# A change to a kernel

A Trainium2 kernel in raw Bass. Each change is traced through the code before it is run; then its result is given, and at the end why.

## The inputs

From the reference program:

~~~python
kernel_name = 'mk_gnn_preln_d4_gnn_r8_08e29d'
~~~

The reference program's inputs, by name, type and shape:

~~~text
x: float32 [12500, 16]
src: int32 [412500]
dst: int32 [412500]
edge_attr_16: float32 [412500, 16]
edge_type_8: int32 [412500]
edge_type_90: int32 [412500]
L0_gnn_W1: float32 [16, 96]
L0_gnn_a_src1: float32 [3, 32]
L0_gnn_a_dst1: float32 [3, 32]
L0_gnn_b1: float32 [96]
L0_gnn_W2: float32 [96, 32]
L0_gnn_a_src2: float32 [1, 32]
L0_gnn_a_dst2: float32 [1, 32]
L0_gnn_b2: float32 [32]
L0_gnn_Wf: float32 [32, 16]
L0_gnn_bf: float32 [16]
L1_gnn_W1: float32 [8, 16, 16]
L1_gnn_root1: float32 [16, 16]
L1_gnn_b1: float32 [16]
L1_gnn_W2: float32 [8, 16, 16]
L1_gnn_root2: float32 [16, 16]
L1_gnn_b2: float32 [16]
L2_gnn_W1: float32 [64, 32]
L2_gnn_b1: float32 [64]
L2_gnn_W2: float32 [16, 64]
L2_gnn_b2: float32 [16]
L3_gnn_Ws: float32 [16, 16]
L3_gnn_Wa: float32 [1, 48]
L3_gnn_weight: float32 [30, 16, 16]
L3_gnn_w_comp: float32 [90, 30]
~~~

## The kernel

This version passes the check below. Parts that the changes do not touch are left out, as marked.

~~~python
from contextlib import ExitStack
import numpy as np
import concourse.bass as bass
from concourse import mybir
F32 = mybir.dt.float32
BF16 = mybir.dt.bfloat16
F16 = mybir.dt.float16
I16 = mybir.dt.int16
I32 = mybir.dt.int32
ALU = mybir.AluOpType
ACT = mybir.ActivationFunctionType
AX = mybir.AxisListType
P = 128
N, FD = 12500, 16
# ... lines 15 to 17 left out
J = 52
# ... lines 19 to 29 left out
NPE = 20
JP = J - NPE
QC = 4
NQ = NPE // QC
NLO, LOW = 7, 896
NHI = -(-NT // NLO)
# ... lines 36 to 43 stand in the diff
        self.nc, self.name, self.stack, self.sems = nc, name, ExitStack(), []
        self.credits = []
    def __enter__(self):
        return self
# ... lines 48 to 51 left out
    def sem(self, name, credit=0):
        s = self.nc.alloc_semaphore(f"{self.name}_{name}")
        self.sems.append(s)
        if credit:
            self.credits.append((s, credit))
        return s
    def grant(self, eng):
        for s, credit in self.credits:
            eng.sem_inc(s, credit)
# ... lines 61 to 65 left out
class Order:
    def __init__(self, eng, sem, base=0):
        self.eng, self.sem, self.base, self.n = eng, sem, base, 0
# ... lines 69 to 71 left out
    def link(self, ins):
        self.step(ins)
        self.eng.wait_ge(self.sem, self.base + self.n)
# ... lines 75 to 91 left out
        stored, iotas, zeroed, zero_ready, ready, dve_o, pool_o = (
            s.sem(n) for n in ("stored", "iotas", "zeroed", "zero_ready", "ready", "dve", "pool"))
# ... lines 94 to 158 left out
def split_ids(nc, g, a):
    with Stage(nc, "split") as s:
# ... lines 161 to 164 left out
        in_, word_ready, low_ready, high_ready, stored, dve_o = (s.sem(n) for n in ("in", "word_ready", "low_ready", "high_ready", "stored",
                                                                         "dve"))
        with nc.Block() as block:
# ... lines 168 to 179 left out
            def _(dve):
# ... lines 181 to 183 left out
                dve.sem_inc(word_ready, 1)
# ... lines 185 to 194 left out
def gather_by_node(nc, g, name, table, index, width, consume, per_turn):
    with Stage(nc, name) as s:
# ... lines 197 to 201 left out
        with nc.Block() as block:
            @block.gpsimd
            def _(pool):
                with pool.Fori(0, NG // 2) as i:
                    for k in range(2):
                        pool.wait_ge(staged[k], i + 1)
                        pool.sem_inc(g.gate, 1)
# ... lines 209 to 233 left out
def node_ranges(nc, g):
    n_rows = P * CSPLIT
    dst_rows = g.dst_d.rearrange("p (k c) -> (p k) c", k=CSPLIT)
    with Stage(nc, "ranges") as r:
        cnt, row_f, row_i = r.sb("cnt", [P, NT]), r.sb("rowf", [P, NT]), r.sb("rowi", [P, NT], I32)
        node_g, cnt_g, seen = r.sb("node", [P, GT]), r.sb("cntg", [P, GT]), r.sb("seen", [P, n_rows])
        with Stage(nc, "heads") as s:
# ... lines 241 to 243 left out
            with nc.Block() as block:
                @block.sync
                def _(sp):
                    with nc.allow_non_contiguous_dma(reason="one word of each row, once"):
# ... lines 248 to 277 left out
        with Stage(nc, "limits") as s:
# ... lines 279 to 288 left out
            with nc.Block() as block:
                @block.sync
                def _(sp):
                    with nc.allow_non_contiguous_dma(reason="one word per partition or node, once"):
# ... lines 293 to 305 left out
                def _(pool):
                    pool.wait_ge(asked, 1)
                    pool.wait_ge(stored, 32)
                    pool.sem_inc(g.gate, 1)
# ... lines 310 to 353 left out
def project(nc, g, name, x, width, weights, cols, table=None, keep=None, put=None, dt=F32):
    if cols <= 512:
        T, per_bank = GT, 512 // cols
        pieces = [(c, c // per_bank, c % per_bank * cols, 0, cols) for c in range(T)]
    else:
        T, most = 1, -(-cols // -(-cols // 512))
        pieces = [(0, n, 0, c, min(most, cols - c)) for n, c in enumerate(range(0, cols, most))]
# ... lines 361 to 365 left out
    with Stage(nc, name) as s:
        rows_in = [s.sb(f"x{k}", [P, T, width]) for k in range(2)]
        turned = [s.sb(f"xt{k}", [width, T * P], dt) for k in range(2)]
        rows_out = [s.sb(f"y{k}", [P, T, cols]) for k in range(2)]
        xt_ps = [s.ps(f"xtp{n}", [P, 512]) for n in range(-(-T // 4))]
        y_ps = [[s.ps(f"yp{k}{n}", [P, 512]) for n in range(banks)] for k in range(2)]
        staged, turned_ps, turned_sb, product, copied, stored, first_copied = (
            [s.sem(f"{n}{k}", c) for k in range(2)] for n, c in
            (("staged", 0), ("tps", 0), ("tsb", 1), ("product", 1), ("copied", 1), ("stored", 16),
             ("first_copied", 1)))
# ... lines 376 to 381 left out
            first = s.sb("first", [P, node_table.shape[1]])
# ... lines 383 to 386 left out
        with nc.Block() as block:
            @block.vector
            def _(dve):
# ... lines 390 to 392 left out
                def turn(i, first=False, last=False):
                    o = Order(dve, dve_o, i * 2)
                    for k in range(2):
# ... lines 396 to 402 left out
                        for n in range(1 if shares else 0, banks):
# ... lines 404 to 407 left out
                            else:
                                t0, m = part[0][0], len(part)
                                ins = dve.tensor_copy(
                                    rows_out[k][:, t0:t0 + m, :],
                                    y_ps[k][n][:, 0:m * cols].rearrange("p (t c) -> p t c", t=m))
# ... lines 413 to 479 left out
            def _(sp):
                s.grant(sp)
                with sp.Fori(0, turns) as i:
                    for k in range(2):
# ... lines 484 to 486 left out
                        if table is None:
                            sp.sem_inc(stored[k], 16)
# ... lines 489 to 498 left out
            def _(pool):
                if expand is None:
                    return
                with pool.Fori(0, turns) as i:
                    for k in range(2):
                        pool.wait_ge(to_put_ready[k], i + 1)
                        pool.sem_inc(g.gate, 1)
# ... lines 506 to 513 left out
                pool.sem_inc(g.gate, 1)
# ... lines 515 to 519 left out
def spread(nc, g, name, values, node_table, expand, width):
    w_t = node_table.shape[1]
    with Stage(nc, name) as s:
        vals = [s.sb(f"v{k}", [P, GT, width]) for k in range(2)]
        row_g = [s.sb(f"row{k}", [P, GT], I32) for k in range(2)]
        first = s.sb("first", [P, w_t])
# ... lines 526 to 529 left out
        with nc.Block() as block:
# ... lines 531 to 545 left out
            def _(pool):
                pool.indirect_dma_start(first[:, :], None, node_table, rows(g.dst_first[:, :])).then_inc(got, 16)
                with pool.Fori(0, NG // 2) as i:
                    for k in range(2):
                        pool.wait_ge(staged[k], i + 1)
                        pool.sem_inc(g.gate, 1)
# ... lines 552 to 556 left out
                pool.wait_ge(ready, 1)
                pool.indirect_dma_start(expand, rows(g.first_row[:, :]), first_v[:, :], None).then_inc(put, 16)
                pool.wait_ge(put, 16)
def scan_sum(dve, out, keep, values, before):
# ... lines 561 to 588 stand in the diff
                    sp.dma_start(self.extra[k][n][:, :, :], chunk(e, i, k)).then_inc(self.extra_in[k], 16)
        turn(0, True)
        with sp.Fori(1, NCH // 2) as i:
            turn(i, False)
    def wait_to_gather(self, pool, turn, k):
        pool.wait_ge(self.done[k], turn + 1)
# ... lines 595 to 606 stand in the diff
            self.gather_chunk(pool, g, table, 0, k)
        with pool.Fori(1, NCH // 2) as i:
            for k in range(2):
                self.gather_chunk(pool, g, table, i, k)
    def store_chunk(self, act, acc, i, k):
        act.wait_ge(self.done[k], i + 2)
        act.dma_start(chunk(acc, i, k), self.sums[k][:, :, :]).then_inc(self.stored[k], 16)
    def all_stored(self, act):
# ... lines 615 to 621 stand in the diff
    def __init__(self, s, sources, width, rest=None):
        self.sources, self.width = sources, width
        self.parts = s.sb("parts", [P, 3, NLO, width, NHI], BF16)
        n = NHI * NLO * width
        rest = s.sb("restt", [P, n])[:, :] if rest is None else rest[:, 0:n]
        self.rest = rest.rearrange("p (h k f) -> p h k f", h=NHI, k=NLO)
        self.ready = s.sem("parts_ready")
    def split(self, dve, o):
# ... lines 630 to 647 left out
        dve.sem_inc(self.ready, 1)
    def column(self, part, k):
        return self.parts[:, part, k, :, :].rearrange("p f h -> p (f h)")
class At:
    def __init__(self, turn, k):
        self.turn, self.k, self.c = turn, k, turn * 2 + k
# ... lines 654 to 659 left out
class Finder:
    def __init__(self, s, g, sources, width, columns, room, rest=None):
        self.g, self.width, self.columns = g, width, columns
        self.first_col, self.groups, self.halves = J - columns, columns // QC, columns // 2
        self.table = SplitTable(s, sources, width, rest)
        self.low = [s.sb(f"low{k}", [P, columns * P], F16) for k in range(2)]
        self.low_hot = [s.sb(f"lowhot{k}", [P, NLO, QC * P], BF16) for k in range(2)]
        self.high = [s.sb(f"high{k}", [P, columns]) for k in range(2)]
        self.high_hot = [s.sb(f"highhot{k}", [P, columns, NHI]) for k in range(2)]
        self.picked = s.sb("picked", [P, 2, width, NHI])
        self.found_ps = [s.ps(f"found{k}", [P, 2, room]) for k in range(2)]
        self.low_built, self.high_built, self.found, self.taken = (
            s.sem(n) for n in ("low_built", "high_built", "found", "taken"))
        self.low_in, self.high_in = ([s.sem(f"{n}{k}") for k in range(2)] for n in ("low_in", "high_in"))
        self.low_v = g.low_d.rearrange("(c m) -> c m", m=J * P)
# ... lines 675 to 693 left out
    def spread_high(self, dve, o, a):
# ... lines 695 to 699 left out
        dve.sem_inc(self.high_built, 1)
# ... lines 701 to 713 left out
    def fetch(self, dve, o, a, n, into, first=False, last=False):
        if n > 0:
            self.take(dve, o, a, n - 1, into, fresh=first and n == 1)
        elif not first:
            self.take(dve, o, a.prev(), self.halves - 1, into)
        if n % 2 == 0:
# ... lines 720 to 722 left out
            elif not last:
# ... lines 724 to 726 left out
    def find(self, pe, a, n, first=False):
# ... lines 728 to 741 left out
def attention_pass(nc, g, name, heads, width, columns, sources, table, expand, sums_d, kinds=False, to_zero=()):
# ... lines 743 to 746 left out
    JG = J - columns
    with Stage(nc, name) as s:
# ... lines 749 to 752 left out
        kind_in = [s.sb(f"kind{k}", [P, J]) for k in range(2)] if kinds else None
        sums = [s.sb(f"sums{k}", [P, J, sums_d.shape[1]]) for k in range(2)]
        scaled = s.sb("scaled", [P, J, heads, width])
        hot = s.sb("hot", [P, J, R8]) if kinds else None
# ... lines 757 to 760 left out
        f = Finder(s, g, sources, W, columns, 256 if W * NHI <= 256 else 512)
        last_step = f.halves - 1
        misc_ps = s.ps("miscp", [P, 512])
        keep_ps, count_ps = misc_ps[:, 0:J], misc_ps[:, J:J + R8]
# ... lines 765 to 786 stand in the diff
                        sp.wait_ge(done, a.c - 1)
                    sp.dma_start(keep_in[k][:, :], chunk(g.keep_d, i, k)).then_inc(edges_in[k], 16)
                    sp.dma_start(dst_in[k][:, :, :], chunk(by_edge(expand), i, k)).then_inc(edges_in[k], 16)
                    if kinds:
                        sp.dma_start(kind_in[k][:, :], chunk(g.type8_d, i, k)).then_inc(edges_in[k], 16)
# ... lines 792 to 797 left out
            def _(pool):
                def gather(a, fresh=False):
                    if not fresh:
                        pool.wait_ge(rows_used, a.c - 1)
# ... lines 802 to 810 stand in the diff
                    for k in range(2):
                        gather(At(i, k))
            @block.vector
            def _(dve):
# ... lines 815 to 822 left out
                def weigh(o, a):
                    i, k = a.turn, a.k
                    dve.wait_ge(edges_in[k], i * (16 * loads) + 16 * loads)
# ... lines 826 to 828 left out
                                 dst_part[1 - k][:, J - 1, h:h + 1])
                    dve.tensor_scalar(penalty[:, :], keep_in[k][:, :], -1.0, BIG, ALU.add, ALU.mult)
                    if kinds:
                        o.step(dve.tensor_tensor(hot[:, :, :], count_ps.unsqueeze(1).to_broadcast([P, J, R8]),
# ... lines 833 to 839 stand in the diff
                    for h in range(heads):
                        last = scan_max(dve, top[k][:, 1:J + 1, h], penalty[:, :], e_[:, :, h], top[k][:, 0, h:h + 1])
                    o.link(last)
                    dve.tensor_tensor(drop[:, 1, :, :], e_[:, :, :], top[k][:, 1:J + 1, :], ALU.subtract)
# ... lines 844 to 846 left out
                def scale(o, a):
# ... lines 848 to 857 left out
                    dve.sem_inc(rows_used, 1)
# ... lines 859 to 861 left out
                def add_up(o, a, step):
                    k = a.k
                    out, before = sums[k], sums[1 - k]
                    scans = hw + heads + (R8 if kinds else 0)
                    share = -(-scans // (last_step - 1))
                    for n in range((step - 2) * share, min(scans, (step - 1) * share)):
                        if n < hw:
                            c, decay, values = n, decay_ps[:, :, n // width], scaled[:, :, n // width, n % width]
                        elif n < hw + heads:
# ... lines 871 to 874 left out
                    if step == last_step:
                        o.link(last)
                        dve.sem_inc(done, 1)
                def turn(o, a, fetches=True, first=False, last=False):
                    old = a.prev()
                    for n in range(f.halves):
                        if fetches:
                            f.fetch(dve, o, a, n, rows_t, first, last)
                        elif n == 0:
# ... lines 884 to 890 left out
                        elif n == 1:
# ... lines 892 to 899 left out
                base, per = o.n, 2 * (f.halves + 12 + (1 if kinds else 0))
                with dve.Fori(1, NCH // 2 - 1) as i:
                    o = Order(dve, dve_o, (i - 1) * per + base)
                    turn(o, At(i, 1))
                    turn(o, At(i + 1, 0))
                    assert o.n == per, (o.n, per)
                o = Order(dve, dve_o, (NCH // 2 - 2) * per + base)
# ... lines 907 to 920 left out
            def _(act):
# ... lines 922 to 927 left out
                with act.Fori(0, NCH // 2) as i:
                    for k in range(2):
# ... lines 930 to 932 left out
                        act.wait_ge(done, a.c + 1)
# ... lines 934 to 943 left out
def carry_over(nc, g, name, sums_d, heads=0, per=0):
    acc = by_edge(sums_d)
    width = sums_d.shape[1]
    hw = heads * per
    sw = hw + 2 * heads
    with Stage(nc, name) as s:
# ... lines 950 to 961 left out
        with nc.Block() as block:
# ... lines 963 to 977 left out
            def _(dve):
# ... lines 979 to 1001 left out
                dve.tensor_tensor(shaped, shaped, factor[:, 1, :, :].unsqueeze(3).to_broadcast([1, P, heads, per]),
# ... lines 1003 to 1006 left out
                for h in range(heads):
                    for c in [hw + h, *range(h * per, (h + 1) * per)]:
# ... lines 1009 to 1017 left out
                for n, t in enumerate((own, from_before)):
                    shaped = t[:, 0:hw].rearrange("p (h c) -> p h c", h=heads)
                    dve.tensor_tensor(shaped, shaped, factor2[:, n, :].unsqueeze(2).to_broadcast([P, heads, per]),
# ... lines 1021 to 1096 left out
def finish_attention(nc, g, name, sums_d, table, bias, heads, width, into, counts=None, shared=False):
    hw = heads * width
    sw = hw + 2 * heads
    with Stage(nc, name) as s:
# ... lines 1101 to 1118 left out
        with nc.Block() as block:
# ... lines 1120 to 1127 left out
            def _(pool):
                with pool.Fori(0, NG // 2) as i:
                    for k in range(2):
                        pool.wait_ge(staged[k], i + 1)
                        pool.sem_inc(g.gate, 1)
# ... lines 1133 to 1136 left out
            def _(dve):
# ... lines 1138 to 1179 left out
                per = 24 if shared else 28
                for k in range(2):
                    stage(0, k)
                with dve.Fori(0, NG // 2 - 1) as i:
                    o = Order(dve, dve_o, i * per)
# ... lines 1185 to 1187 left out
                    assert o.n == per, (name, o.n)
                o = Order(dve, dve_o, (NG // 2 - 1) * per)
# ... lines 1190 to 1202 left out
def project_hidden(nc, g, name, mid, mid_w, w_in, b_in, hid, w_out, cols, table, kept, expand):
# ... lines 1204 to 1206 left out
    with Stage(nc, name) as s:
        turned, low, high = (s.sb(n, [mid_w if n == "turned" else hid, GT * P]) for n in ("turned", "low", "high"))
        bent = [s.sb(f"bent{k}", [hid, GT * P]) for k in range(2)]
        rows_out = [s.sb(f"y{k}", [P, GT, cols]) for k in range(2)]
        to_put = [s.sb(f"v{k}", [P, GT, vw]) for k in range(2)]
        row_g = [s.sb(f"row{k}", [P, GT], I32) for k in range(2)]
        first, first_v = s.sb("first", [P, cols]), s.sb("firstv", [P, vw])
        turned_ps = [s.ps(f"turnedp{n}", [P, C0]) for n in range(2)]
        hid_ps = [s.ps(f"hidp{n}", [P, C0]) for n in range(2)]
        y_ps = s.ps("yp", [P, GT * cols])
# ... lines 1217 to 1219 left out
        stored, out = ([s.sem(f"{n}{k}") for k in range(2)] for n in ("stored", "out"))
        spans = ((0, C0), (C0, C1))
        sa = SELU_SCALE * SELU_ALPHA
        with nc.Block() as block:
            @block.tensor
            def _(pe):
                def project(G):
# ... lines 1227 to 1229 left out
                    for t in range(GT):
                        last = pe.matmul(y_ps[:, t * cols:(t + 1) * cols], bent[G % 2][:, t * P:(t + 1) * P],
# ... lines 1232 to 1262 left out
            def _(dve):
                o = Order(dve, dve_o)
                def take(G):
# ... lines 1266 to 1271 left out
                    dve.sem_inc(y_taken, 1)
                    dve.tensor_copy(kept[:, grp, :], rows_out[k][:, :, :])
                    dve.tensor_copy(row_g[k][:, :], g.start_row[:, grp])
                    dve.tensor_copy(to_put[k][:, :, :], rows_out[k][:, :, cols - vw:]).then_inc(to_put_ready, 1)
                for G in range(NG):
# ... lines 1277 to 1285 left out
                    dve.sem_inc(split, 2)
# ... lines 1287 to 1294 left out
                dve.tensor_copy(first_v[:, :], first[:, cols - vw:]).then_inc(ready, 1)
# ... lines 1296 to 1318 left out
def relation_pass(nc, g, name, table, index_d, sums_d, h, spread_w, expand=None):
    first = expand is not None
    extras = [by_edge(g.keep_t), by_edge(g.high_t), by_edge(g.type8_t)] + (
        [by_edge(expand)] if first else [by_edge(g.norm_t)]) + [by_edge(t) for t in (g.lane_t, g.tile_t)]
    JH = J // 2
# ... lines 1324 to 1330 stand in the diff
        high_hot = [s.sb(f"highhot{k}", [P, NPE, NHI]) for k in range(2)]
        picked = s.sb("picked", [P, QC, FD, NHI])
        h_row = [s.sb(f"hrow{k}", [P, QC * FD]) for k in range(2)]
        h_col = [s.sb(f"hcol{k}", [QC * FD, P]) for k in range(2)]
# ... lines 1335 to 1362 left out
        G_END = NCH * NQ
        with nc.Block() as block:
            @block.sync
            def _(sp):
# ... lines 1367 to 1373 stand in the diff
                    sp.dma_start(low[k][:, :], low_v[bass.ds(i * 2 + k, 1), JP * P:J * P].rearrange("o m -> (o m)")
                                 .partition_broadcast(P)).then_inc(low_in[k], 16)
                    if not fresh:
                        sp.wait_ge(b.done[k], i + 1)
                    for n, e in enumerate(b.extras):
                        sp.dma_start(b.extra[k][n][:, :, :], chunk(e, i, k)).then_inc(b.extra_in[k], 16)
# ... lines 1380 to 1388 left out
            def _(dve):
# ... lines 1390 to 1418 left out
                def weigh(o, G, k, q):
                    dve.wait_ge(dve_o, o.base + o.n)
                    dve.wait_ge(kinds_ready, G + 1)
                    dve.tensor_tensor(by_kind[:, :, :, :], kinds_ps[:, :, :, :],
                                      hot[k][:, JP + q * QC:JP + (q + 1) * QC, :].unsqueeze(2)
                                      .to_broadcast([P, QC, FD, R8]), ALU.mult).then_inc(weighed, 1)
                def gather_kinds(o, G, k, q):
                    dve.wait_ge(weighed, G + 1)
                    o.step(dve.tensor_reduce(b.rows[k][:, JP + q * QC:JP + (q + 1) * QC, :],
                                             by_kind[:, :, :, :], AX.X, ALU.add))
                def prepare(o, i, k):
# ... lines 1430 to 1432 left out
                    o.step(dve.tensor_tensor(high_hot[k][:, :, :],
                                             count_ps[:, 0:NHI].unsqueeze(1).to_broadcast([P, NPE, NHI]),
                                             high[:, JP:].unsqueeze(2).to_broadcast([P, NPE, NHI]), ALU.is_equal))
                    some = slice(0 if first else JP, J)
# ... lines 1437 to 1450 left out
                    else:
                        scale = b.extra[k][3][:, :, :].rearrange("p j o -> p (j o)")
                        o.link(dve.tensor_tensor(hot[k][:, JP:, :], hot_v,
                                                 scale[:, JP:].unsqueeze(2).to_broadcast([P, NPE, R8]), ALU.mult))
# ... lines 1455 to 1464 left out
                def finish(o, i, k):
                    rows_, sums = b.rows[k], b.sums[k]
                    b.wait_rows(dve, i, k)
                    o.link(dve.tensor_tensor(rows_[:, 0:JP, :], rows_[:, 0:JP, :],
                                             scale_ps[k][:, 0:JP].unsqueeze(2).to_broadcast([P, JP, FD]), ALU.mult))
# ... lines 1470 to 1473 left out
                    last.then_inc(b.done[k], 1)
                    dve.wait_ge(b.done[k], i + 2)
# ... lines 1476 to 1512 left out
                base, per = o.n, 2 * ((5 if first else 4) + 2 * NQ + 1)
                with dve.Fori(1, NCH // 2 - 1) as i:
                    o = Order(dve, dve_o, (i - 1) * per + base)
                    turn(o, i)
                    assert o.n == per, (o.n, per)
                o = Order(dve, dve_o, (NCH // 2 - 2) * per + base)
# ... lines 1519 to 1523 left out
            def _(pe):
# ... lines 1525 to 1544 left out
                def turn_rows(G, at, fresh=False):
# ... lines 1546 to 1548 left out
                    pe.sem_inc(g.gate, 1)
# ... lines 1550 to 1674 left out
def sheaf_pass(nc, g, name, w1, w2, b1, b2, values, table, expand, sums_d):
    F2, W = 2 * FD, FD + 1
    MW = FD + 2
    with Stage(nc, name) as s:
# ... lines 1679 to 1716 left out
        index_in, low_in, high_in_s, edges_in, gathered, stored, placed = (
            [s.sem(f"{n}{k}") for k in range(2)] for n in ("index_in", "low_in", "high_in", "edges_in", "gathered",
# ... lines 1719 to 1727 left out
        with nc.Block() as block:
            @block.sync
            def _(sp):
                s.grant(sp)
                def turn(a, fresh=False):
                    i, k, c = a.turn, a.k, a.c
                    if not fresh:
                        sp.wait_ge(gathered[k], i * (16 * SJP))
                    sp.dma_start(index[k][:, :], chunk(g.src_id, i, k)).then_inc(index_in[k], 16)
# ... lines 1737 to 1744 left out
                    for t, d in ((keep_in[k], g.keep_d), (src_in[k], g.src_fd)):
                        sp.dma_start(t[:, :], chunk(d, i, k)).then_inc(edges_in[k], 16)
                    sp.dma_start(dst_in[k][:, :, :], chunk(by_edge(expand), i, k)).then_inc(edges_in[k], 16)
# ... lines 1748 to 1753 left out
            def _(pool):
                def ready_to_gather(a, fresh=False):
                    if not fresh:
                        pool.wait_ge(ends_ready, a.c - 1)
                    pool.wait_ge(index_in[a.k], a.turn * 16 + 16)
                    pool.sem_inc(g.gate, 1)
                def gather(a, j):
                    pool.indirect_dma_start(rows_t[a.k][:, j, :], None, table, rows(index[a.k][:, j:j + 1]))\
                        .then_inc(gathered[a.k], 16)
                def scatters(a, first=False, gathers=None):
# ... lines 1764 to 1767 left out
                    pool.sem_inc(g.gate, 1)
                    for j in range(J):
                        r = j % NSUM
                        if not (first and j < NSUM):
                            pool.wait_ge(summed[k][r], i * (16 * per_table) + 16 * (j // NSUM))
                            pool.sem_inc(g.gate, 1)
# ... lines 1774 to 1777 left out
                        if j == J // 2 and not (first and k == 0):
# ... lines 1779 to 1781 left out
                            pool.sem_inc(to_add_free[b.k], 1)
# ... lines 1783 to 1799 left out
            def _(dve):
# ... lines 1801 to 1822 left out
                def spread_high(o, a):
# ... lines 1824 to 1829 left out
                    dve.sem_inc(high_built, 1)
# ... lines 1831 to 1841 left out
                def fetch(o, a, n, first=False, last=False):
                    if n > 0:
                        take(o, a, n - 1, fresh=first and n == 1)
                    elif not first:
                        take(o, a.prev(), SN - 1)
                    if n % 2 == 0:
# ... lines 1848 to 1850 left out
                        elif not last:
                            build_low(a.next(), 0)
                def begin(o, a):
                    i, k = a.turn, a.k
                    dve.wait_ge(edges_in[k], i * 48 + 48)
# ... lines 1856 to 1860 left out
                    dve.wait_ge(gathered[k], i * (16 * SJP) + 16 * SJP)
# ... lines 1862 to 1866 left out
                    dve.sem_inc(ends_ready, 1)
# ... lines 1868 to 1871 left out
                def compare(o, a, js):
# ... lines 1873 to 1877 left out
                    if js.stop == J:
# ... lines 1879 to 1881 left out
                        dve.sem_inc(same_ready, 1)
                def reflect(o, a, part):
# ... lines 1884 to 1891 left out
                    elif part == 2:
# ... lines 1893 to 1895 left out
                    elif part == 3:
# ... lines 1897 to 1899 left out
                    elif part == 4:
# ... lines 1901 to 1903 left out
                    elif part == 5:
# ... lines 1905 to 1908 left out
                        dve.sem_inc(cut, 1)
                    else:
# ... lines 1911 to 1914 left out
                        dve.sem_inc(cut, 1)
                def sum_by_dst(o, a, first=False):
# ... lines 1917 to 1923 left out
                    dve.sem_inc(summed_dst, 1)
# ... lines 1925 to 1965 left out
                base, per = o.n, 2 * 44
                with dve.Fori(1, NCH // 2 - 2) as i:
                    o = Order(dve, dve_o, (i - 1) * per + base)
                    turn(o, At(i, 1))
                    turn(o, At(i + 1, 0))
                    assert o.n == per, o.n
                o = Order(dve, dve_o, (NCH // 2 - 3) * per + base)
# ... lines 1973 to 2231 left out
def split_operands(nc, g, name, h, h_parts, w, w_parts):
    cols = w.shape[1]
    with Stage(nc, name) as s:
        short_h, rest_h = s.sb("shorth", [P, NT, FD], BF16), s.sb("resth", [P, NT, FD])
        short_w, long_w, rest_w = [s.sb(f"shortw{n}", [FD, cols], BF16) for n in range(3)], s.sb("longw", [FD, cols]), \
            s.sb("restw", [FD, cols])
# ... lines 2238 to 2265 left out
class TypedFinder(Finder):
    def __init__(self, s, g, sources, columns, types):
        super().__init__(s, g, sources, FD + 1, columns, 256)
        self.type_rows = [s.sb(f"types{k}", [P, columns * P], I32) for k in range(2)]
        self.type_hot = [s.sb(f"typehot{k}", [P, QC * P], BF16) for k in range(2)]
        self.kinds = s.sb("kinds", [P, 3, FD, FD], BF16)
        self.mapped = s.sb("mapped", [P, 2, FD, FD])
        self.kind_ps = [s.ps(f"kindp{k}", [P, 2, FD, FD]) for k in range(2)]
        self.type_in = [s.sem(f"types_in{k}") for k in range(2)]
        self.kinds_in, self.kinds_ready, self.looked, self.applied = (
            s.sem(n) for n in ("kinds_in", "kinds_ready", "looked", "applied"))
        self.type_v = types.rearrange("(c m) o -> c (m o)", m=J * P)
    def split_kinds(self, dve, o, raw, rest):
        dve.wait_ge(self.kinds_in, 16)
        for n in range(3):
            t = raw if n == 0 else rest
            part = self.kinds[:, n, :, :].rearrange("p o i -> p i o")
# ... lines 2283 to 2285 left out
        dve.sem_inc(self.kinds_ready, 1)
# ... lines 2287 to 2298 left out
    def look(self, pe, a, n, first=False):
# ... lines 2300 to 2303 left out
        for c in range(2):
            col = (n % 2) * 2 + c
            for part in range(3):
                last = pe.matmul(self.kind_ps[n % 2][:, c, :, :].rearrange("p o i -> p (o i)"),
                                 hot[:, col * P:(col + 1) * P],
                                 self.kinds[:, part, :, :].rearrange("p o i -> p (o i)"), start=part == 0,
# ... lines 2310 to 2322 left out
def typed_attention_pass(nc, g, name, columns, sources, table, expand, types, attr, attr_w, sums_d):
    W = FD + 1
    JG = J - columns
    with Stage(nc, name) as s:
# ... lines 2327 to 2331 left out
        dst_part = [s.sb(f"dst{k}", [P, J]) for k in range(2)]
        scaled, weight = s.sb("scaled", [P, J, FD]), s.sb("weight", [P, J])
        raw, rest = s.sb("raw", [P, FD, FD]), s.sb("rawrest", [P, FD, FD])
        f = TypedFinder(s, g, sources, columns, types)
# ... lines 2336 to 2343 stand in the diff
            @block.sync
            def _(sp):
# ... lines 2346 to 2352 stand in the diff
                        sp.wait_ge(done, a.c - 1)
                    sp.dma_start(keep_in[k][:, :], chunk(g.keep_d, i, k)).then_inc(edges_in[k], 16)
                    sp.dma_start(dst_in[k][:, :], chunk(by_edge(expand), i, k).rearrange("p j o -> p (j o)"))\
                        .then_inc(edges_in[k], 16)
                    sp.dma_start(attr_in[k][:, :, :], chunk(attr, i, k)).then_inc(edges_in[k], 16)
# ... lines 2358 to 2365 left out
            def _(pool):
                def gather(a, fresh=False):
                    if not fresh:
                        pool.wait_ge(rows_used, a.c - 1)
# ... lines 2370 to 2378 stand in the diff
                    for k in range(2):
                        gather(At(i, k))
            @block.vector
            def _(dve):
# ... lines 2383 to 2389 left out
                def begin(o, a):
                    i, k = a.turn, a.k
                    at = attr_in[k]
                    dve.wait_ge(edges_in[k], i * 48 + 48)
# ... lines 2394 to 2396 left out
                                             attr_ps.unsqueeze(1).to_broadcast([P, J, FD]), ALU.mult))
                def weigh(o, a):
                    k = a.k
                    o.link(dve.tensor_reduce(weight[:, :], attr_in[k][:, :, :], AX.X, ALU.add))
# ... lines 2401 to 2407 stand in the diff
                                             weight_ps.unsqueeze(2).to_broadcast([P, J, FD]), ALU.mult))
                    dve.sem_inc(rows_used, 1)
                def add_up(o, a, step):
                    k = a.k
# ... lines 2412 to 2417 left out
                    if step == last_step:
                        o.link(last)
                        dve.sem_inc(done, 1)
                def turn(o, a, fetches=True, first=False, last=False):
                    old = a.prev()
                    for n in range(f.halves):
                        if fetches:
                            f.fetch(dve, o, a, n, rows_t, first, last)
                        elif n == 0:
# ... lines 2427 to 2437 left out
                        elif n == 1:
                            weigh(o, old)
                        elif n == 2:
# ... lines 2441 to 2448 left out
                base, per = o.n, 2 * (2 * f.halves + 8)
                with dve.Fori(1, NCH // 2 - 1) as i:
                    o = Order(dve, dve_o, (i - 1) * per + base)
                    turn(o, At(i, 1))
                    turn(o, At(i + 1, 0))
                    assert o.n == per, (o.n, per)
                o = Order(dve, dve_o, (NCH // 2 - 2) * per + base)
# ... lines 2456 to 2471 left out
            def _(act):
                with act.Fori(0, NCH // 2) as i:
                    for k in range(2):
                        a = At(i, k)
                        act.wait_ge(done, a.c + 1)
# ... lines 2477 to 2504 left out
def attention_layers(nc, a, g):
    with Stage(nc, "gat") as s:
# ... lines 2507 to 2535 left out
        with Stage(nc, "gat1n") as t:
# ... lines 2537 to 2542 left out
            attention_pass(nc, g, "gat2_e", h2, c2, 12, [kept[:, :, 0:33]], table2, g.expand["att2"], sums2,
                           kinds=True)
# ... lines 2545 to 2551 left out
def relation_layers(nc, a, g):
    with Stage(nc, "rgcn") as s:
# ... lines 2554 to 2568 left out
        with Stage(nc, "rgcn_t"):
            with nc.Block() as block:
                @block.vector
                def _(dve):
                    for raw, out in zip(raw_w, spread_w):
                        for c in range(QC):
                            cols = slice(c * R8 * FD, (c + 1) * R8 * FD)
                            dve.tensor_copy(out[:, cols].rearrange("p (o r) -> p o r", r=R8),
                                            raw[:, cols].rearrange("p (r o) -> p o r", r=R8))
# ... lines 2578 to 2625 left out
class Arrays:
    pass
def declare(nc, a, g, w):
# ... lines 2629 to 2634 left out
    g.gate = w.sem("gate")
# ... lines 2636 to 2705 left out
~~~

## The check

Each version is built for the chip and then run in the instruction-level simulator with its race detector on. The run must end, and the outputs must be finite and agree with the reference within bounds. A version can fail by a data race, a semaphore race, a deadlock, NaN or inf, wrong values, a read of memory that it has not written, or a refusal by the build. The simulator fills memory that was never written with NaN and refuses most reads of bytes that still belong to an earlier tile.

## Change 1, to the kernel above

~~~diff
--- before.py
+++ after.py
@@ -36,8 +36,6 @@
 SEVENTH = 147.0
 assert all(t * 147 >> 10 == t // 7 for t in range(NT + 1))
 CSPLIT = 8
-DRAIN = 6
-LONG_DRAIN = 8
 CROW = EP // CSPLIT
 class Stage:
     def __init__(self, nc, name):
@@ -561,28 +559,42 @@
     return dve.tensor_tensor_scan(out, keep, values, before, ALU.mult, ALU.add)
 def scan_max(dve, out, penalty, values, before):
     return dve.tensor_tensor_scan(out, penalty, values, before, ALU.add, ALU.max)
-def drain_some(pool, g, gathered, turn, cols, j, each=DRAIN):
-    if j > 0 and j % each == 0:
-        pool.wait_ge(gathered, turn * (16 * cols) + 16 * j)
-        pool.sem_inc(g.gate, 1)
+class Landings:
+    def __init__(self, s, cols, in_flight=None, each=None):
+        self.cols, self.slots, self.each = cols, in_flight or 1, each
+        self.landed = [[s.sem(f"landed{k}{r}") for r in range(self.slots)] for k in range(2)]
+        self.per = [len(range(r, cols, self.slots)) for r in range(self.slots)]
+    def sem(self, k, j):
+        return self.landed[k][j % self.slots]
+    def all_of(self, eng, turn, k):
+        for sem, n in zip(self.landed[k], self.per):
+            eng.wait_ge(sem, turn * (16 * n) + 16 * n)
+    def hold(self, pool, g, turn, k, j):
+        if self.slots > 1 and j >= self.slots:
+            r = j % self.slots
+            pool.wait_ge(self.landed[k][r], turn * (16 * self.per[r]) + 16 * (j // self.slots))
+            pool.sem_inc(g.gate, 1)
+        elif self.each and j > 0 and j % self.each == 0:
+            pool.wait_ge(self.landed[k][0], turn * (16 * self.cols) + 16 * j)
+            pool.sem_inc(g.gate, 1)
 class EdgeBuffers:
-    def __init__(self, s, g, table_w, index_d, extras, sums_w, cols=J):
-        self.index_d, self.extras, self.cols = index_d, extras, cols
+    def __init__(self, s, g, table_w, index_d, extras, sums_w, landings):
+        self.index_d, self.extras, self.landings, self.cols = index_d, extras, landings, landings.cols
         self.rows = [s.sb(f"rows{k}", [P, J, table_w]) for k in range(2)]
         self.index = [s.sb(f"index{k}", [P, J], I32) for k in range(2)]
         self.extra = [[s.sb(f"extra{n}{k}", [P, J, e.shape[2]]) for n, e in enumerate(extras)] for k in range(2)]
         self.keep = [e[0][:, :, :].rearrange("p j o -> p (j o)") for e in self.extra]
         self.sums = [s.sb(f"sums{k}", [P, J, sums_w]) for k in range(2)]
-        self.index_in, self.extra_in, self.gathered, self.used, self.done, self.stored = (
+        self.index_in, self.extra_in, self.used, self.done, self.stored = (
             [s.sem(f"{n}{k}", c) for k in range(2)] for n, c in
-            (("index_in", 0), ("extra_in", 0), ("gathered", 0), ("used", 0), ("done", 1), ("stored", 16)))
+            (("index_in", 0), ("extra_in", 0), ("used", 0), ("done", 1), ("stored", 16)))
         self.stage = s
     def load(self, sp):
         self.stage.grant(sp)
         def turn(i, first):
             for k in range(2):
                 if not first:
-                    sp.wait_ge(self.gathered[k], i * (16 * self.cols))
+                    self.landings.all_of(sp, i - 1, k)
                 sp.dma_start(self.index[k][:, :], chunk(self.index_d, i, k)).then_inc(self.index_in[k], 16)
                 sp.wait_ge(self.done[k], i + 1)
                 for n, e in enumerate(self.extras):
@@ -595,12 +607,12 @@
         pool.wait_ge(self.index_in[k], turn * 16 + 16)
     def gather_column(self, pool, table, k, j):
         pool.indirect_dma_start(self.rows[k][:, j, :], None, table, rows(self.index[k][:, j:j + 1]))\
-            .then_inc(self.gathered[k], 16)
+            .then_inc(self.landings.sem(k, j), 16)
     def gather_chunk(self, pool, g, table, turn, k):
         self.wait_to_gather(pool, turn, k)
         pool.sem_inc(g.gate, 1)
         for j in range(self.cols):
-            drain_some(pool, g, self.gathered[k], turn, self.cols, j)
+            self.landings.hold(pool, g, turn, k, j)
             self.gather_column(pool, table, k, j)
     def gather(self, pool, g, table):
         for k in range(2):
@@ -615,7 +627,7 @@
         for k in range(2):
             act.wait_ge(self.stored[k], 16 * (NCH // 2) + 16)
     def wait_rows(self, dve, i, k):
-        dve.wait_ge(self.gathered[k], i * (16 * self.cols) + 16 * self.cols)
+        self.landings.all_of(dve, i, k)
     def wait_extra(self, dve, i, k):
         dve.wait_ge(self.extra_in[k], (i + 1) * (16 * len(self.extras)))
 class SplitTable:
@@ -765,22 +777,22 @@
         decay_ps, weight_ps = (misc_ps[:, n:n + J * heads].rearrange("p (j h) -> p j h", h=heads)
                                for n in (J + R8, J + R8 + J * heads))
         dve_o, rows_used, done, dropped, raised = (s.sem(n) for n in ("dve", "rows_used", "done", "dropped", "raised"))
-        index_in, edges_in, gathered, stored = ([s.sem(f"{n}{k}") for k in range(2)]
-                                                for n in ("index_in", "edges_in", "gathered", "stored"))
+        index_in, edges_in, stored = ([s.sem(f"{n}{k}") for k in range(2)]
+                                      for n in ("index_in", "edges_in", "stored"))
+        landings = Landings(s, JG, in_flight=2) if kinds else Landings(s, JG)
         acc = by_edge(sums_d)
         loads = 3 if kinds else 2
         if to_zero:
             zero = s.sb("zero", [P, max([NT * t.shape[1] for t in by_edge_z] +
                                         [t.shape[0] * t.shape[1] // P for t in by_source_z])])
             zero_ready, zeroed_whole, zeroed = s.sem("zero_ready"), s.sem("zeroed_whole"), s.sem("zeroed")
-        each = LONG_DRAIN if kinds else DRAIN
         with nc.Block() as block:
             @block.sync
             def _(sp):
                 def turn(a, fresh=False):
                     i, k = a.turn, a.k
                     if not fresh:
-                        sp.wait_ge(gathered[k], i * (16 * JG))
+                        landings.all_of(sp, i - 1, k)
                     sp.dma_start(index[k][:, :], chunk(g.src_id, i, k)).then_inc(index_in[k], 16)
                     f.load(sp, a, fresh)
                     if not fresh:
@@ -802,9 +814,9 @@
                     pool.wait_ge(index_in[a.k], a.turn * 16 + 16)
                     pool.sem_inc(g.gate, 1)
                     for j in range(JG):
-                        drain_some(pool, g, gathered[a.k], a.turn, JG, j, each)
+                        landings.hold(pool, g, a.turn, a.k, j)
                         pool.indirect_dma_start(rows_t[a.k][:, j, :], None, table, rows(index[a.k][:, j:j + 1]))\
-                            .then_inc(gathered[a.k], 16)
+                            .then_inc(landings.sem(a.k, j), 16)
                 for k in range(2):
                     gather(At(0, k), fresh=True)
                 with pool.Fori(1, NCH // 2) as i:
@@ -833,7 +845,7 @@
                                                  kind_in[k][:, :].unsqueeze(2).to_broadcast([P, J, R8]),
                                                  ALU.is_equal))
                     o.link(dve.tensor_copy(top[k][:, 0, :], top[1 - k][:, J, :]))
-                    dve.wait_ge(gathered[k], i * (16 * JG) + 16 * JG)
+                    landings.all_of(dve, i, k)
                     f.all_taken(dve, a)
                     o.link(dve.tensor_tensor(e_[:, :, :], rows_t[k][:, :, width:W], dst_part[k][:, :, :], ALU.add))
                     o.link(dve.scalar_tensor_tensor(e_[:, :, :], e_[:, :, :], SLOPE, e_[:, :, :], ALU.mult, ALU.max))
@@ -1324,7 +1336,7 @@
     counted_js = slice(0, JH) if first else slice(JH, J)
     W1, W2 = 2 * NHI * FD, QC * R8 * FD
     with Stage(nc, name) as s:
-        b = EdgeBuffers(s, g, FD, index_d, extras, FD, JP)
+        b = EdgeBuffers(s, g, FD, index_d, extras, FD, Landings(s, JP, in_flight=3) if first else Landings(s, JP, each=16))
         short = SplitTable(s, [h[:, :, :]], FD)
         low = [s.sb(f"low{k}", [P, NPE * P], F16) for k in range(2)]
         low_hot = [s.sb(f"lowhot{k}", [P, NLO, QC * P], BF16) for k in range(2)]
@@ -1367,7 +1379,7 @@
                 b.stage.grant(sp)
                 def turn(i, k, fresh):
                     if not fresh:
-                        sp.wait_ge(b.gathered[k], i * (16 * JP))
+                        b.landings.all_of(sp, i - 1, k)
                     sp.dma_start(b.index[k][:, :], chunk(b.index_d, i, k)).then_inc(b.index_in[k], 16)
                     if not fresh:
                         sp.wait_ge(low_built, i * (2 * NQ) + (k - 1) * NQ)
@@ -2336,8 +2348,9 @@
         misc_ps = s.ps("miscp", [P, 512])
         keep_ps, weight_ps, attr_ps = misc_ps[:, 0:J], misc_ps[:, J:2 * J], misc_ps[:, 2 * J:2 * J + FD]
         dve_o, cleared, rows_used, done = (s.sem(n) for n in ("dve", "cleared", "rows_used", "done"))
-        index_in, edges_in, gathered, stored = ([s.sem(f"{n}{k}") for k in range(2)]
-                                                for n in ("index_in", "edges_in", "gathered", "stored"))
+        index_in, edges_in, stored = ([s.sem(f"{n}{k}") for k in range(2)]
+                                      for n in ("index_in", "edges_in", "stored"))
+        landings = Landings(s, JG, each=JG - 1)
         acc = by_edge(sums_d)
         last_step = f.halves - 1
         with nc.Block() as block:
@@ -2346,7 +2359,7 @@
                 def turn(a, fresh=False):
                     i, k = a.turn, a.k
                     if not fresh:
-                        sp.wait_ge(gathered[k], i * (16 * JG))
+                        landings.all_of(sp, i - 1, k)
                     sp.dma_start(index[k][:, :], chunk(g.idx90_d, i, k)).then_inc(index_in[k], 16)
                     f.load(sp, a, fresh)
                     if not fresh:
@@ -2370,9 +2383,9 @@
                     pool.wait_ge(index_in[a.k], a.turn * 16 + 16)
                     pool.sem_inc(g.gate, 1)
                     for j in range(JG):
-                        drain_some(pool, g, gathered[a.k], a.turn, JG, j)
+                        landings.hold(pool, g, a.turn, a.k, j)
                         pool.indirect_dma_start(rows_t[a.k][:, j, :], None, table, rows(index[a.k][:, j:j + 1]))\
-                            .then_inc(gathered[a.k], 16)
+                            .then_inc(landings.sem(a.k, j), 16)
                 for k in range(2):
                     gather(At(0, k), fresh=True)
                 with pool.Fori(1, NCH // 2) as i:
@@ -2401,7 +2414,7 @@
                     o.link(dve.tensor_tensor(weight[:, :], weight[:, :], dst_part[k][:, :], ALU.add))
                 def scale(o, a):
                     i, k = a.turn, a.k
-                    dve.wait_ge(gathered[k], i * (16 * JG) + 16 * JG)
+                    landings.all_of(dve, i, k)
                     dve.wait_ge(f.applied, a.c * f.halves + f.halves)
                     o.link(dve.tensor_tensor(weight_ps, weight[:, :], rows_t[k][:, :, FD], ALU.add))
                     o.link(dve.tensor_tensor(scaled[:, :, :], rows_t[k][:, :, 0:FD],
~~~

### Trace

**1. The hunks in order.**
- `DRAIN` and `LONG_DRAIN` are deleted.
- `drain_some` is replaced by `Landings`, which holds semaphores `landed{k}{r}`, the counts `per`, and the methods `sem`, `all_of` and `hold`.
- `EdgeBuffers` takes `landings` instead of `cols`. `gathered` leaves its semaphore list, and `load`, `gather_column`, `gather_chunk` and `wait_rows` use the new object.
- `attention_pass` uses `in_flight=2` if `kinds`, else one semaphore per k with no intermediate hold. Its sync wait, pool increments and vector wait change.
- `relation_pass` uses 3 slots when `first`, else one slot with `each=16`. Its sync wait changes.
- `typed_attention_pass` uses one slot with `each=JG - 1`. Three waits and the increment change.
- No tile, PSUM bank or shape changes.

**2. Slot arithmetic, two slots.** For `gat2_e`, `columns` is 12, so JG = 52 - 12 = 40 and `per` = [20, 20]. In turn 0, j=0 and j=1 issue with no hold. At j=2, r=0, the wait is `0 + 16 * (2 // 2)` = 16, and only gather 0 has incremented `landed[k][0]`, so the value 16 is its full completion. At j=3 the same holds for r=1. At j=39, r=1, the wait is 16*19 = 304; gathers 1, 3, ..., 37 are nineteen in number. Each hold asks for exactly what has been issued on that semaphore. The Trainium skill's page on DMA warns that two DMAs sharing a semaphore can satisfy an intermediate count together. Here only one is in flight per semaphore, so no partial count is read.

**3. Three slots.** JP = 52 - 20 = 32. `range(0,32,3)` has 11 entries, `range(1,32,3)` has 11, and `range(2,32,3)` has 10, which sum to 32. At j=3, r=0, the wait is 16. At j=31, r=1, it is 16*10 = 160, and the prior gathers on r=1 are 1, 4, ..., 28, ten of them. In turn 5 the base for r=2 is 5*160 = 800, which matches five full turns. The bases and the totals in `all_of` agree.

**4. Is the first gather of a later turn unprotected?** For j below `slots`, `hold` does nothing, so gather 0 of turn i could share a semaphore with the last gather of turn i-1. In attention, `pool.wait_ge(rows_used, a.c - 1)` precedes it. Chunk c needs c-1 increments, hence chunks 0..c-2, and c-2 is the same k one turn earlier. The vector engine increments `rows_used` in `scale`, after `landings.all_of(dve, i, k)` in `weigh`. Independently, `index_in` for turn i is raised by a load that follows `landings.all_of(sp, i - 1, k)`. In relation, `wait_to_gather` needs `done[k] >= turn + 1`; with credit 1 this means `turn` finishes, each after `b.wait_rows`. Old increments are complete before new ones start.

**5. Can the new turn's increments meet an old wait?** The vector wait for turn i is `i*16n + 16n` on each slot. Turn i+1 on the same k cannot issue until `rows_used` or `done` moves, which comes after that wait. The sync wait for turn i-1 precedes the index load that turn i's gathers need. Both consumers have only one set of increments that can meet them. A multi-semaphore `all_of` is a conjunction of complete totals; it does not matter in which order they land.

**6. One slot, no hold (`kinds` false).** `self.slots > 1` is false and `self.each` is None, so all JG gathers go out on one semaphore. Intermediate values are then ambiguous, but nobody waits on one: the only waits are `all_of`, at `turn*16*JG + 16*JG`. Does overlap harm data? Gather j writes `rows_t[k][:, j, :]`, a different column each time, and reads index column j, which sync rewrites only after `all_of`. Disjoint destinations need no mutual order.

**7. Ring pressure.** The old code drained every 6. The hang page names too many descriptors in the 16 KiB/partition carveout as a cause. A gather of 128 rows is about 9 descriptors per engine and side, by analogy with the page's 128-partition transfer. Both k buffers outstanding, with fewer than 52 columns each, give under 936. Sixteen partitions of 16 KiB at 16 B hold 16384 descriptors, or 1024 per engine. This estimate stays below the room; the exact ring split is not stated.

**8. `each` variants.** Relation second pass: JP=32, hold at j=16 only, waiting `turn*512 + 256`. Sixteen gathers were issued in the turn, all on slot 0, so this is a full count. Typed: the hold is at j=JG-1, waiting 16*(JG-1), again everything issued. The typed `columns` argument is left out; for JG above 1 the arithmetic holds.

**9. Sync formula.** The old value was `i*(16*JG)`. The new one for one slot is `(i-1)*16*JG + 16*JG`, which is equal. Fori starts at 1, so i-1 is 0 or more. Subtraction from a loop value is already used in `(i - 1) * per + base`. First trips pass `fresh=True` or `first`, skipping it; `a.turn` is an int in turn 0.

**10. Do removed waits order anything else?** Each drain carried a `pool.sem_inc(g.gate, 1)`. No printed line waits on `gate`, and the tensor engine increments it too. `gat2_e` goes from 4 to 38 hold increments per chunk. Sheaf already has an increment in its per-column loop, so such volumes are not new.

**11. Names.** `s.sem` appends every new semaphore to the stage list, so they are treated like `gathered`. `landed{k}{r}` gives distinct names, with at most 6 instead of 2, against the 256 on the core, of which some are reserved. Does some unseen line still name `drain_some`, `DRAIN` or `b.gathered`? The relation pool body and part of sheaf's are left out. Sheaf keeps its own `gathered`, still allocated. No printed line retains a removed name; the rest cannot be decided here.

**12. Deadlock.** Each hold waits only on gathers already issued, which need nothing further from pool. `all_of` totals are reached because `per` sums to `cols`. No cycle is added.

**13. Weighing.** The riskiest access is the reuse of `landed[k][r]` at j below `slots` in a new turn, closed by `pool.wait_ge(rows_used, a.c - 1)` and, in relation, `pool.wait_ge(self.done[k], turn + 1)`. Left over are unseen references and the ring depth. The forecast is a pass.

Verdict before the run: it passes the check (chance of passing: 84 in 100).

### Result

The version passed the check. It also gave the right result on a Trainium2 chip.

## Why change 1 passed

A near version failed with a semaphore race:

~~~text
SemaphoreRace: Pool (I-6746) waits for semaphore $119 gat2_e_gathered0 >= 16, which can be met by Pool (I-6741) (incremented it to 16) and also by Pool (I-6744) (incremented it to 32): on hardware the wait may pass after either.
~~~

From that version to this one (the hunks that bear on the fault; 10 others are left out):

~~~diff
--- before.py
+++ after.py
@@ -37,5 +37,4 @@
 assert all(t * 147 >> 10 == t // 7 for t in range(NT + 1))
 CSPLIT = 8
-FREE, PAIR, TRIPLE, RARE, ONCE = ("free", 0), ("flight", 2), ("flight", 3), ("each", 16), ("each", JP - 1)
 CROW = EP // CSPLIT
 class Stage:
@@ -561,15 +560,25 @@
 def scan_max(dve, out, penalty, values, before):
     return dve.tensor_tensor_scan(out, penalty, values, before, ALU.add, ALU.max)
-def hold_back(pool, g, gathered, turn, cols, j, rule):
-    what, n = rule
-    if what == "each" and j > 0 and j % n == 0:
-        pool.wait_ge(gathered, turn * (16 * cols) + 16 * j)
-        pool.sem_inc(g.gate, 1)
-    if what == "flight" and j >= n:
-        pool.wait_ge(gathered, turn * (16 * cols) + 16 * (j - n + 1))
-        pool.sem_inc(g.gate, 1)
+class Landings:
+    def __init__(self, s, cols, in_flight=None, each=None):
+        self.cols, self.slots, self.each = cols, in_flight or 1, each
+        self.landed = [[s.sem(f"landed{k}{r}") for r in range(self.slots)] for k in range(2)]
+        self.per = [len(range(r, cols, self.slots)) for r in range(self.slots)]
+    def sem(self, k, j):
+        return self.landed[k][j % self.slots]
+    def all_of(self, eng, turn, k):
+        for sem, n in zip(self.landed[k], self.per):
+            eng.wait_ge(sem, turn * (16 * n) + 16 * n)
+    def hold(self, pool, g, turn, k, j):
+        if self.slots > 1 and j >= self.slots:
+            r = j % self.slots
+            pool.wait_ge(self.landed[k][r], turn * (16 * self.per[r]) + 16 * (j // self.slots))
+            pool.sem_inc(g.gate, 1)
+        elif self.each and j > 0 and j % self.each == 0:
+            pool.wait_ge(self.landed[k][0], turn * (16 * self.cols) + 16 * j)
+            pool.sem_inc(g.gate, 1)
 class EdgeBuffers:
-    def __init__(self, s, g, table_w, index_d, extras, sums_w, cols=J, rule=FREE):
-        self.index_d, self.extras, self.cols, self.rule = index_d, extras, cols, rule
+    def __init__(self, s, g, table_w, index_d, extras, sums_w, landings):
+        self.index_d, self.extras, self.landings, self.cols = index_d, extras, landings, landings.cols
         self.rows = [s.sb(f"rows{k}", [P, J, table_w]) for k in range(2)]
         self.index = [s.sb(f"index{k}", [P, J], I32) for k in range(2)]
@@ -769,6 +778,7 @@
                                for n in (J + R8, J + R8 + J * heads))
         dve_o, rows_used, done, dropped, raised = (s.sem(n) for n in ("dve", "rows_used", "done", "dropped", "raised"))
-        index_in, edges_in, gathered, stored = ([s.sem(f"{n}{k}") for k in range(2)]
-                                                for n in ("index_in", "edges_in", "gathered", "stored"))
+        index_in, edges_in, stored = ([s.sem(f"{n}{k}") for k in range(2)]
+                                      for n in ("index_in", "edges_in", "stored"))
+        landings = Landings(s, JG, in_flight=2) if kinds else Landings(s, JG)
         acc = by_edge(sums_d)
         loads = 3 if kinds else 2
@@ -777,5 +787,4 @@
                                         [t.shape[0] * t.shape[1] // P for t in by_source_z])])
             zero_ready, zeroed_whole, zeroed = s.sem("zero_ready"), s.sem("zeroed_whole"), s.sem("zeroed")
-        rule = PAIR if kinds else FREE
         with nc.Block() as block:
             @block.sync
@@ -806,7 +815,7 @@
                     pool.sem_inc(g.gate, 1)
                     for j in range(JG):
-                        hold_back(pool, g, gathered[a.k], a.turn, JG, j, rule)
+                        landings.hold(pool, g, a.turn, a.k, j)
                         pool.indirect_dma_start(rows_t[a.k][:, j, :], None, table, rows(index[a.k][:, j:j + 1]))\
-                            .then_inc(gathered[a.k], 16)
+                            .then_inc(landings.sem(a.k, j), 16)
                 for k in range(2):
                     gather(At(0, k), fresh=True)
@@ -837,5 +846,5 @@
                                                  ALU.is_equal))
                     o.link(dve.tensor_copy(top[k][:, 0, :], top[1 - k][:, J, :]))
-                    dve.wait_ge(gathered[k], i * (16 * JG) + 16 * JG)
+                    landings.all_of(dve, i, k)
                     f.all_taken(dve, a)
                     o.link(dve.tensor_tensor(e_[:, :, :], rows_t[k][:, :, width:W], dst_part[k][:, :, :], ALU.add))
@@ -1328,5 +1337,5 @@
     W1, W2 = 2 * NHI * FD, QC * R8 * FD
     with Stage(nc, name) as s:
-        b = EdgeBuffers(s, g, FD, index_d, extras, FD, JP, TRIPLE if first else RARE)
+        b = EdgeBuffers(s, g, FD, index_d, extras, FD, Landings(s, JP, in_flight=3) if first else Landings(s, JP, each=16))
         short = SplitTable(s, [h[:, :, :]], FD)
         low = [s.sb(f"low{k}", [P, NPE * P], F16) for k in range(2)]
~~~

The most fragile place is a hold that waits while a later gather is already in flight. In the near version `gat2_e` used `("flight", 2)` on one semaphore. At j=2 it waited for 16*(2-2+1) = 16 after gathers 0 and 1 had both been issued. The message says that `gat2_e_gathered0 >= 16` can be met by I-6741 or I-6744, so the wait does not prove that gather 0 landed. The Trainium skill's page on DMA gives the same rule: two DMAs in flight must not share a semaphore when an intermediate count is waited on.

Now `return self.landed[k][j % self.slots]` gives gathers 0 and 1 separate semaphores. At j=2, `hold` asks `landed[k][0]` for 16*(2//2) = 16, and gather 0 is the only increment issued on it. At j=39 it asks slot 1 for 304, exactly its nineteen earlier gathers. The variants with one slot wait only for everything issued so far: 256 at j=16 in the relation pass, 16*(JG-1) in the typed pass, and the full turn in `all_of`.

Across turns, `pool.wait_ge(rows_used, a.c - 1)` and the index load after `landings.all_of(sp, i - 1, k)` keep new increments behind the old waits in attention. `per` sums to the columns (20+20, 11+11+10), so every `all_of` can be met.

The trace in hindsight. The forecast was right. Step 2 decided it: one gather in flight per semaphore, so 16 at j=2 and 304 at j=39 are complete totals. Steps 3, 4, 5 and 8 extend this to three slots, turn boundaries and the single-slot holds. One detail of step 7 was wrong: the old code drained every 6 except in `gat2_e`, which drained every 8 by `each = LONG_DRAIN if kinds else DRAIN`; the estimate does not depend on it. Step 7 rested on an analogy for descriptor counts (2*52*9 = 936 against 1024), and step 4 assumed that the unprinted relation pool body uses `wait_to_gather`. Step 11 left stale names open; the build and run settle that no reached line uses one. The pass and the chip run also show that the removed drains and the extra `g.gate` increments did no harm in this case.

To carry over. When DMAs are allowed to overlap, check at each partial wait that every increment issued so far on that semaphore is needed to reach the value; otherwise a later DMA in flight together with the counted ones can meet it. A wait for everything issued so far, or a semaphore for each in-flight slot with its own per-turn count, avoids that.
